# A change to a kernel

A Trainium2 kernel in raw Bass for eight cores. Each change is traced through the code before it is run; then its result is given, and at the end why.

## The inputs

From the reference program:

~~~python
kernel_name = 'mk_adaln_d1_jaxref_1024_08621f'
def setup_inputs(seed: int = 0):
    np.random.seed(seed)
    _w = jnp.asarray
    def _L0_attn_setup():
        import jax, jax.numpy as jnp
        import numpy as np
        B, L, D = (8, 4096, 1024)
        EPS = 1e-05
        key = jax.random.key(seed)
        ks = jax.random.split(key, 8)
        s = 0.02
        return {'x': jax.random.normal(ks[0], (B, L, D), dtype=jnp.float32), 'decay': jnp.full((D,), 0.9, dtype=jnp.float32), 'Wr': jax.random.normal(ks[1], (D, D), dtype=jnp.float32) * s, 'br': jnp.zeros((D,), dtype=jnp.float32), 'Wg': jax.random.normal(ks[2], (D, D), dtype=jnp.float32) * s, 'bg': jnp.zeros((D,), dtype=jnp.float32), 'Wo': jax.random.normal(ks[3], (D, D), dtype=jnp.float32) * s, 'bo': jnp.zeros((D,), dtype=jnp.float32), 'ln_w': jnp.ones((D,), dtype=jnp.float32), 'ln_b': jnp.zeros((D,), dtype=jnp.float32)}
    _L0_attn_in = _L0_attn_setup()
    def _L0_ffn_setup():
        import jax, jax.numpy as jnp
        import numpy as np
        BITS = 8
        LORA_RANK = 16
        LORA_ALPHA = 32
        SCALING = LORA_ALPHA / LORA_RANK
        def fake_quant_weight(w, bits=BITS):
            qmax = 2.0 ** (bits - 1) - 1
            scale = jnp.max(jnp.abs(w)) / qmax
            wq = jnp.clip(jnp.round(w / scale), -qmax - 1, qmax) * scale
            return w + jax.lax.stop_gradient(wq - w)
        def qat_lora_linear(x, W, b, A, B):
            Wq = fake_quant_weight(W)
            base = jnp.einsum('bsi,oi->bso', x, Wq) + b
            lora = jnp.einsum('bsr,or->bso', jnp.einsum('bsi,ri->bsr', x, A), B)
            return base + SCALING * lora
        key = jax.random.key(seed)
        ks = jax.random.split(key, 9)
        d, f = (1024, 4096)
        s_in = 1.0 / np.sqrt(d)
        s_ff = 1.0 / np.sqrt(f)
        return {'hidden_states': jax.random.normal(ks[0], (4, 2048, d), jnp.float32), 'W_fc': jax.random.normal(ks[1], (f, d), jnp.float32) * s_in, 'b_fc': jnp.zeros((f,), jnp.float32), 'A_fc': jax.random.normal(ks[2], (LORA_RANK, d), jnp.float32) * s_in, 'B_fc': jnp.zeros((f, LORA_RANK), jnp.float32), 'W_proj': jax.random.normal(ks[3], (d, f), jnp.float32) * s_ff, 'b_proj': jnp.zeros((d,), jnp.float32), 'A_proj': jax.random.normal(ks[4], (LORA_RANK, f), jnp.float32) * s_ff, 'B_proj': jnp.zeros((d, LORA_RANK), jnp.float32)}
    _L0_ffn_in = _L0_ffn_setup()
    _L0_c = _w((lambda *s: np.random.randn(*s).astype(np.float32) * 0.05)(16, 1024))
    _L0_wmod = _w((lambda *s: np.random.randn(*s).astype(np.float32) * 0.05)(1024, 6 * 1024) * (1024 ** -0.5))
    _d = {
        "L0_attn_x": _L0_attn_in["x"],
        "L0_attn_decay": _L0_attn_in["decay"],
        "L0_attn_Wr": _L0_attn_in["Wr"],
        "L0_attn_br": _L0_attn_in["br"],
        "L0_attn_Wg": _L0_attn_in["Wg"],
        "L0_attn_bg": _L0_attn_in["bg"],
        "L0_attn_Wo": _L0_attn_in["Wo"],
        "L0_attn_bo": _L0_attn_in["bo"],
        "L0_attn_ln_w": _L0_attn_in["ln_w"],
        "L0_attn_ln_b": _L0_attn_in["ln_b"],
        "L0_ffn_W_fc": _L0_ffn_in["W_fc"],
        "L0_ffn_b_fc": _L0_ffn_in["b_fc"],
        "L0_ffn_A_fc": _L0_ffn_in["A_fc"],
        "L0_ffn_B_fc": _L0_ffn_in["B_fc"],
        "L0_ffn_W_proj": _L0_ffn_in["W_proj"],
        "L0_ffn_b_proj": _L0_ffn_in["b_proj"],
        "L0_ffn_A_proj": _L0_ffn_in["A_proj"],
        "L0_ffn_B_proj": _L0_ffn_in["B_proj"],
        "L0_c": _L0_c,
        "L0_wmod": _L0_wmod,
    }
    _x0 = _d["L0_attn_x"]
    _d["L0_attn_x"] = jax.random.normal(jax.random.fold_in(jax.random.key(seed), 1), (16, 2048, 1024), dtype=_x0.dtype)
    del _x0
    return _d
~~~

## The kernel

This version passes the check below. Parts that the changes do not touch are left out, as marked.

~~~python
import numpy as np
import concourse.bass as bass
import concourse.mybir as mybir
from concourse.bass_utils import run_bass_kernel_spmd
F32 = mybir.dt.float32
BF16 = mybir.dt.bfloat16
AF = mybir.ActivationFunctionType
ALU = mybir.AluOpType
AX = mybir.AxisListType
D = 1024
FF = 4096
NB = 2
L = 2048
KC = D // 128
FC = FF // 128
R = 16
EPS = 1e-5
RND = 12582912.0
NCH = L // 128
LAG = 2
NR = 6
WO_AT, LN2_AT, T2_AT, LF_AT, FC_AT = 4, 18, 30, 34, 36
LP_AT, PR_AT, OUT_AT = 69, 71, 104
LN_AT, TG_AT, Z_AT = 92, 106, 112
Q_AT = 10
def build_program():
    nc = bass.Bass("TRN2", target_bir_lowering=False)
    x_d = nc.dram_tensor("x", [NB, L, D], F32, kind="ExternalInput")
    c_d = nc.dram_tensor("cvec", [NB, D], F32, kind="ExternalInput")
    wmod_d = nc.dram_tensor("wmod", [D, 6 * D], F32, kind="ExternalInput")
    decay_d = nc.dram_tensor("decay", [D], F32, kind="ExternalInput")
    wr_d = nc.dram_tensor("Wr", [D, D], F32, kind="ExternalInput")
    br_d = nc.dram_tensor("br", [D], F32, kind="ExternalInput")
    wg_d = nc.dram_tensor("Wg", [D, D], F32, kind="ExternalInput")
    bg_d = nc.dram_tensor("bg", [D], F32, kind="ExternalInput")
    wo_d = nc.dram_tensor("Wo", [D, D], F32, kind="ExternalInput")
    bo_d = nc.dram_tensor("bo", [D], F32, kind="ExternalInput")
    lnw_d = nc.dram_tensor("ln_w", [D], F32, kind="ExternalInput")
    lnb_d = nc.dram_tensor("ln_b", [D], F32, kind="ExternalInput")
    wfc_d = nc.dram_tensor("W_fc", [FF, D], F32, kind="ExternalInput")
    bfc_d = nc.dram_tensor("b_fc", [FF], F32, kind="ExternalInput")
    afc_d = nc.dram_tensor("A_fc", [R, D], F32, kind="ExternalInput")
    Bfc_d = nc.dram_tensor("B_fc", [FF, R], F32, kind="ExternalInput")
    wpr_d = nc.dram_tensor("W_proj", [D, FF], F32, kind="ExternalInput")
    bpr_d = nc.dram_tensor("b_proj", [D], F32, kind="ExternalInput")
    apr_d = nc.dram_tensor("A_proj", [R, FF], F32, kind="ExternalInput")
    Bpr_d = nc.dram_tensor("B_proj", [D, R], F32, kind="ExternalInput")
    out_d = nc.dram_tensor("out", [NB, L, D], F32, kind="ExternalOutput")
    wqfc_h = nc.dram_tensor("wqfc_h", [FC, 128, D], BF16)
    wqpr_h = nc.dram_tensor("wqpr_h", [FC, 128, D], BF16)
    A = nc.alloc_sbuf_tensor
    wrT = A("wrT", [128, KC * D], BF16)
    wgT = A("wgT", [128, KC * D], BF16)
    woT = A("woT", [128, NB * KC * D], BF16)
    gb_rep = A("gb_rep", [128, NB * D], F32)
# ... lines 56 to 70 left out
    ps_sc = nc.alloc_psum_tensor("ps_sc", [128, 512], F32)
    ps_t = nc.alloc_psum_tensor("ps_t", [128, 512], F32)
    ps_f = nc.alloc_psum_tensor("ps_f", [128, 1024], F32)
    ps_p = nc.alloc_psum_tensor("ps_p", [128, 2048], F32)
    ps_tb = ps_t[:].bitcast(BF16)
    S = nc.alloc_semaphore
    DF, OM, BR, BG, LW, LB = 0, 8, 16, 24, 32, 40
    Z, ONE, RNDC = vecs[:, 48:49], vecs[:, 49:50], vecs[:, 50:51]
    NRND, IOT, EPSC = vecs[:, 51:52], vecs[:, 52:53], vecs[:, 53:54]
    MFC, IFC, MPR, IPR = (vecs[:, 54 + i:55 + i] for i in range(4))
    IFC2, IPR2 = vecs[:, 58:59], vecs[:, 59:60]
    cm_p0 = [nc.sbuf_tensor("woF", [128, KC * D], F32),
             nc.sbuf_tensor("wst", [128, 4 * D], F32),
             nc.sbuf_tensor("wmodf", [128, 4 * D], F32),
             nc.sbuf_tensor("mod_sb", [2, 6 * D], F32),
             nc.sbuf_tensor("brow", [64, D], F32),
             nc.sbuf_tensor("bo_keep", [128, D], F32),
             nc.sbuf_tensor("bp_keep", [128, D], F32),
             nc.sbuf_tensor("cT", [128, 2 * KC], F32),
             nc.sbuf_tensor("sel", [2, 256], F32),
             nc.sbuf_tensor("meanb", [128, 128], F32)]
# ... lines 92 to 104 left out
    WS = [(wg_d, wgT), (wr_d, wrT), (wo_d, woF)]
    MB = [ps_sc[0:2, :], ps_t[0:2, :], ps_f[0:2, 0:512], ps_f[0:2, 512:1024]]
    NVL = 10
# ... lines 108 to 126 left out
    def setup_gpsimd(gp):
        gp.wait_ge(s_one, 1)
        gp.iota(IOT, pattern=[[0, 1]], base=0, channel_multiplier=1, allow_small_or_imprecise_dtypes=True)
        gp.iota(id_f[:], pattern=[[1, 128]], base=0, channel_multiplier=0,
                allow_small_or_imprecise_dtypes=True).then_inc(s_iota, 1)
        for b in range(NB):
            gp.dma_start(cT[:, b * KC:(b + 1) * KC],
                         c_d.ap()[b:b + 1, :].rearrange("o (c p) -> p (o c)", p=128),
                         allow_slow_non_contiguous=True).then_inc(s_vld, 16)
        for q in range(3 * KC):
            if q >= 2:
# ... lines 138 to 142 left out
            if q == 1:
                for o, d in ((DF, decay_d), (BR, br_d), (BG, bg_d), (LW, lnw_d), (LB, lnb_d)):
                    gp.dma_start(vecs[:, o:o + 8], col(d), allow_slow_non_contiguous=True).then_inc(s_vld, 16)
                gp.dma_start(bfc_fm[:], col(bfc_d), allow_slow_non_contiguous=True).then_inc(s_vld, 16)
                gp.dma_start(brow[0:1, :], rowv(bo_d)).then_inc(s_vld, 16)
                gp.dma_start(brow[32:33, :], rowv(bpr_d)).then_inc(s_vld, 16)
# ... lines 149 to 245 left out
    def setup_scalar(sc):
# ... lines 247 to 262 left out
        sc.wait_ge(s_ltr, 1)
        sc.activation(afcT[:], ps_f[:, 0:KC * R], AF.Identity, bias=Z).then_inc(s_lev, 1)
        sc.wait_ge(s_ltr, 2)
        sc.activation(aprT[:], ps_f[:, 512:1024], AF.Identity, bias=Z).then_inc(s_lev, 1)
        for q in range(10):
            dst = bfcT[0:R, q * 512:(q + 1) * 512] if q < 8 else bprT[0:R, (q - 8) * 512:(q - 7) * 512]
            sc.wait_ge(s_ltr, q + 3)
            sc.activation(dst, ps_f[0:R, (q % 2) * 512:(q % 2 + 1) * 512], AF.Identity,
                          bias=vecs[0:R, 48:49]).then_inc(s_lev, 1)
    def setup_tensor(te):
# ... lines 273 to 296 left out
        for hh in range(2):
            o = ps_p[:, hh * 512:(hh + 1) * 512]
            for k in range(KC):
                te.matmul(o, lnbb[:, k * 128:(k + 1) * 128], woF[:, k * D + hh * 512:k * D + (hh + 1) * 512],
                          start=(k == 0), stop=False)
            te.matmul(o, ones1[0:1, :], brow[0:1, hh * 512:(hh + 1) * 512], start=False, stop=True)
        for hh in range(2):
            mm = te.matmul(ps_p[:, 1024 + hh * 512:1024 + (hh + 1) * 512], ones1[32:33, :],
                           brow[32:33, hh * 512:(hh + 1) * 512], start=True, stop=True)
            if hh == 1:
                mm.then_inc(s_bop, 1)
# ... lines 308 to 323 left out
        for b in range(NB):
# ... lines 325 to 328 left out
            for gi, off in enumerate((2 * D, 5 * D)):
                for hh in range(2):
                    mm = te.matmul(ps_p[:, gi * 1024 + hh * 512:gi * 1024 + (hh + 1) * 512],
                                   sel[:, b * 128:(b + 1) * 128],
                                   mod_sb[:, off + hh * 512:off + (hh + 1) * 512], start=True, stop=True)
                    if gi == 1 and hh == 1:
                        mm.then_inc(s_gar, 1)
        te.wait_ge(s_lld, 32)
        for k in range(KC):
            tr = te.transpose(ps_f[:, k * R:(k + 1) * R], wst[0:R, k * 128:(k + 1) * 128], id_f[0:R, 0:R])
            if k == KC - 1:
                tr.then_inc(s_ltr, 1)
        for j in range(FC):
            tr = te.transpose(ps_f[:, 512 + j * R:512 + (j + 1) * R], wst[32:32 + R, j * 128:(j + 1) * 128],
                              id_f[32:32 + R, 32:32 + R])
            if j == FC - 1:
                tr.then_inc(s_ltr, 1)
        te.wait_ge(s_bld, 16 * 40)
        for q in range(10):
            te.wait_ge(s_lev, q + 1)
            for jj in range(4):
                tr = te.transpose(ps_f[0:R, (q % 2) * 512 + jj * 128:(q % 2) * 512 + (jj + 1) * 128],
                                  lst_b[:, (4 * q + jj) * R:(4 * q + jj + 1) * R], id_f[:])
                if jj == 3:
# ... lines 353 to 361 left out
    UV, YH = 4096, 2048
# ... lines 363 to 390 left out
    s_gx, s_gs, s_gv, s_gd, s_gm, s_gn, s_gt, s_ge = (
        S("s_gx"), S("s_gs"), S("s_gv"), S("s_gd"), S("s_gm"), S("s_gn"), S("s_gt"), S("s_ge"))
    s_zmm, s_zev, s_uv = S("s_zmm"), S("s_zev"), S("s_uv")
    s_qml, s_qld, s_qout = ([S(f"{n}{i}") for i in range(2)] for n in ("s_qml", "s_qld", "s_qout"))
    s_wl = [S(f"s_wl{i}") for i in range(NR)]
# ... lines 396 to 402 left out
    s_lf, s_sf, s_lp, s_sp = S("s_lf"), S("s_sf"), S("s_lp"), S("s_sp")
    s_fmm, s_gelu, s_pmm, s_pev, s_oa, s_out = (
        S("s_fmm"), S("s_gelu"), S("s_pmm"), S("s_pev"), S("s_oa"), S("s_out"))
    def yi(k, b):
        return 8 * (k // 4) + 4 * b + k % 4
    def granules(po):
        f = lambda p: max(0, min(64, (p - Q_AT) * 64 // 88))
        return range(f(po), f(po + 1))
    def gran_src(g):
        if g < FC:
            return wfc_d.ap()[g * 128:(g + 1) * 128, :]
        r, qf = (g - FC) // 4, (g - FC) % 4
        return wpr_d.ap()[r * 128:(r + 1) * 128, qf * D:(qf + 1) * D]
    def gate_sync(sy, c):
        for b in range(NB):
            g = 2 * c + b
            if c:
                sy.wait_ge(s_gn, g - 1)
            if g:
                sy.wait_ge(s_gx, 16 * g)
            sy.dma_start(xg[:, b * D:(b + 1) * D],
                         x_d.ap()[b, c * 128:(c + 1) * 128, :]).then_inc(s_gx, 16)
    def out_x_sync(sy, c):
        for b in range(NB):
            g, o = 2 * c + b, (c % 2) * 2 + b
            if c >= 2:
                sy.wait_ge(s_out, 16 * (g - 3))
            if g:
                sy.wait_ge(s_xl, 16 * g)
            sy.dma_start(x1[:, o * D:(o + 1) * D],
                         x_d.ap()[b, c * 128:(c + 1) * 128, :]).then_inc(s_xl, 16)
    def store_sync(sy, c, b):
        g, o = 2 * c + b, (c % 2) * 2 + b
        sy.wait_ge(s_oa, 2 * (g + 1))
        if g:
            sy.wait_ge(s_out, 16 * g)
        sy.dma_start(out_d.ap()[b, c * 128:(c + 1) * 128, :], x1[:, o * D:(o + 1) * D]).then_inc(s_out, 16)
# ... lines 440 to 454 left out
    def max_sync(sy, g):
        if g >= 2:
            sy.wait_ge(s_red, 2 * (g - 1))
            sy.wait_ge(s_qml[g % 2], 16 * (g // 2))
        sy.dma_start(qload[:, (g % 2) * D:(g % 2 + 1) * D], gran_src(g)).then_inc(s_qml[g % 2], 16)
    def q_load_sync(sy, g):
        if g >= 2:
            sy.wait_ge(s_wq, g - 1)
            sy.wait_ge(s_qld[g % 2], 16 * (g // 2))
        else:
            sy.wait_ge(s_red, 128)
            sy.wait_ge(s_qml[g], 16 * 32)
        sy.dma_start(qload[:, (g % 2) * D:(g % 2 + 1) * D], gran_src(g)).then_inc(s_qld[g % 2], 16)
    def q_store_sync(sy, g):
        sy.wait_ge(s_qev, g + 1)
        if g >= 2:
            sy.wait_ge(s_qout[g % 2], 16 * (g // 2))
        src = qst[:, (g % 2) * D:(g % 2 + 1) * D]
        if g < FC:
            sy.dma_start(wqfc_h.ap()[g, :, :], src).then_inc(s_qout[g % 2], 16)
        else:
            r, qf = (g - FC) // 4, (g - FC) % 4
            sy.dma_start(wqpr_h.ap()[8 * qf:8 * (qf + 1), :, 128 * r:128 * (r + 1)].rearrange("j p c -> p j c"),
                         src.rearrange("p (j c) -> p j c", j=8)).then_inc(s_qout[g % 2], 16)
    def main_sync(sy):
        gate_sync(sy, 0)
        for w in range(NCH + LAG):
            c = w - LAG
            for po in range(128):
                if po == LN_AT and w + 1 < NCH:
                    gate_sync(sy, w + 1)
                if w == 0 and po == 0:
# ... lines 487 to 500 left out
                if po == 0:
                    out_x_sync(sy, c)
                if FC_AT - 6 <= po < FC_AT - 6 + 64:
                    ring_sync(sy, c, po - FC_AT + 6)
                if po == OUT_AT + 8:
                    store_sync(sy, c, 0)
                    store_sync(sy, c, 1)
        sy.wait_ge(s_out, 16 * 2 * NCH)
    def hist_gpsimd(gp, t):
        h0 = (t // 128 % 3) * YH + (t % 128) * 16
        gp.wait_ge(s_y, 2 * (t + 1))
        if t >= 384 and t % 128 == 0:
            gp.wait_ge(s_wo, 2 * (t // 128 - 2))
        gp.tensor_scalar(y_fm[:, h0:h0 + 16].rearrange("p (s x) -> p s x", s=2),
                         y_s[:, 64 * (t % 4):64 * (t % 4) + 64].rearrange("p (s x) -> p s x", s=2)[:, :, 17:32:2],
                         1.0, None, op0=ALU.mult).then_inc(s_hist, 1)
    def uv_gpsimd(gp, c, e):
        n = 8 * c + e
        uv3 = uv_st[:, (c % 2) * UV:(c % 2 + 1) * UV].rearrange("p (t x) -> p t x", x=32)
        cu = 16 * (e // 4) + 2 * (e % 4)
        gp.wait_ge(s_zev, n + 1)
        for b in range(NB):
            gp.tensor_scalar(uv3[:, :, cu + 8 * b], zt[:, (n % 2) * 256 + b * 128:(n % 2) * 256 + (b + 1) * 128],
# ... lines 524 to 531 left out
    def x_bias_gpsimd(gp, c, b):
        g, o = 2 * c + b, (c % 2) * 2 + b
        gp.wait_ge(s_xl, 16 * (g + 1))
        gp.tensor_tensor(x1[:, o * D:(o + 1) * D], x1[:, o * D:(o + 1) * D], bo_rep[:, b * D:(b + 1) * D],
                         op=ALU.add).then_inc(s_xa, 1)
    def x_bias2_gpsimd(gp, c, b):
        g, o = 2 * c + b, (c % 2) * 2 + b
        gp.wait_ge(s_an, g + 1)
        gp.tensor_tensor(x1[:, o * D:(o + 1) * D], x1[:, o * D:(o + 1) * D], bp_rep[:, b * D:(b + 1) * D],
                         op=ALU.add).then_inc(s_xb, 1)
    def out_add_gpsimd(gp, c, i):
        b, hh, o = i // 2, i % 2, (c % 2) * 2 + i // 2
        xs = x1[:, o * D + hh * 512:o * D + (hh + 1) * 512]
        gp.wait_ge(s_pev, 4 * c + i + 1)
        gp.wait_ge(s_xb, 2 * c + b + 1)
        gp.tensor_tensor(xs, xs, tmpo[:, (i % 2) * 512:(i % 2 + 1) * 512], op=ALU.add).then_inc(s_oa, 1)
    def main_gpsimd(gp):
        for e in range(KC):
            uv_gpsimd(gp, 0, e)
        for w in range(NCH + LAG):
            c = w - LAG
            for po in range(128):
                if w < NCH:
                    hist_gpsimd(gp, 128 * w + po)
                if Z_AT < po <= Z_AT + KC and w + 1 < NCH:
                    uv_gpsimd(gp, w + 1, po - Z_AT - 1)
                if c < 0:
                    continue
# ... lines 560 to 565 left out
    def var_vector(ve, st):
        ve.tensor_tensor(st[:, 2:11:8], st[:, 0:9:8], st[:, 0:9:8], op=ALU.mult)
        ve.drain()
        ve.tensor_tensor(st[:, 3:12:8], st[:, 1:10:8], st[:, 2:11:8], op=ALU.subtract)
    def rstd_vector(ve, st):
        ve.reciprocal(st[:, 4:13:8], st[:, 6:15:8])
        ve.drain()
        for b in range(NB):
            ve.tensor_scalar(st[:, 8 * b + 5:8 * b + 6], st[:, 8 * b:8 * b + 1], st[:, 8 * b + 4:8 * b + 5], -1.0,
                             op0=ALU.mult, op1=ALU.mult)
    def gate_var_vector(ve, c):
        ve.wait_ge(s_gs, 2 * c + 2)
        var_vector(ve, sg)
        ve.drain().then_inc(s_gv, 1)
    def gate_rstd_vector(ve, c):
        ve.wait_ge(s_gd, c + 1)
        rstd_vector(ve, sg)
        ve.drain().then_inc(s_gm, 1)
    def ln2_var_vector(ve, c):
        ve.wait_ge(s_as, 2 * c + 2)
        var_vector(ve, sa_)
        ve.drain().then_inc(s_av, 1)
    def ln2_rstd_vector(ve, c):
        ve.wait_ge(s_ad, c + 1)
        rstd_vector(ve, sa_)
        ve.drain().then_inc(s_am, 1)
    def y_var_vector(ve, c):
        var_vector(ve, sy_)
        ve.drain().then_inc(s_yv, 1)
    def y_rstd_vector(ve, c):
        ve.wait_ge(s_yd, c + 1)
        ve.reciprocal(sy_[:, 4:13:8], sy_[:, 6:15:8])
        ve.drain()
    def max_vector(ve, h):
        g, hh = h // 2, h % 2
        ve.wait_ge(s_qml[g % 2], 16 * (g // 2 + 1))
        ve.tensor_reduce(mx[:, 2:3], qload[:, (g % 2) * D + hh * 512:(g % 2) * D + (hh + 1) * 512], axis=AX.X,
                         op=ALU.max, apply_absolute_value=True)
        ve.drain()
        cl = 0 if g < FC else 1
        ve.tensor_tensor(mx[:, cl:cl + 1], mx[:, cl:cl + 1], mx[:, 2:3], op=ALU.max).then_inc(s_red, 1)
        ve.drain()
# ... lines 608 to 624 left out
    def round_vector(ve, g):
        iscale = IFC if g < FC else IPR
        q = qload[:, (g % 2) * D:(g % 2 + 1) * D]
        ve.wait_ge(s_qld[g % 2], 16 * (g // 2 + 1))
        ve.tensor_scalar(q, q, iscale, RND, op0=ALU.mult, op1=ALU.add).then_inc(s_qr, 1)
    def gram_vector(ve, c, b):
        o = 8 * b
        ve.wait_ge(s_wo, 2 * c + b + 1)
        ve.tensor_tensor(gjunk[:], ps_t[:, 0:128], id_f[:], op=ALU.mult)
        ve.tensor_scalar(sy_[:, o:o + 1], ps_t[:, 128:129], 1.0 / D, None, op0=ALU.mult)
        ve.drain()
        ve.tensor_reduce(sy_[:, o + 7:o + 8], gjunk[:], axis=AX.X, op=ALU.add).then_inc(s_gr, 1)
        ve.drain()
        ve.tensor_scalar(sy_[:, o + 1:o + 2], sy_[:, o + 7:o + 8], 1.0 / D, None, op0=ALU.mult)
        ve.drain()
    def att_vector(ve, c, i):
        b, hh, o = i // 2, i % 2, (c % 2) * 2 + i // 2
        xs = x1[:, o * D + hh * 512:o * D + (hh + 1) * 512]
        ve.wait_ge(s_xa, 2 * c + b + 1)
        ve.scalar_tensor_tensor(xs, ps_p[:, i * 512:(i + 1) * 512], sy_[:, 8 * b + 4:8 * b + 5], xs,
                                op0=ALU.mult, op1=ALU.add).then_inc(s_wev, 1)
    def out_vector(ve, c, i):
        b, hh = i // 2, i % 2
        ve.wait_ge(s_pmm, FC * (c + 1))
        if 4 * c + i >= 2:
            ve.wait_ge(s_oa, 4 * c + i - 1)
        ve.tensor_tensor(tmpo[:, (i % 2) * 512:(i % 2 + 1) * 512], ps_p[:, i * 512:(i + 1) * 512],
                         gb_rep[:, b * D + hh * 512:b * D + (hh + 1) * 512], op=ALU.mult).then_inc(s_pev, 1)
# ... lines 653 to 673 left out
    def main_vector(ve):
# ... lines 675 to 686 left out
        ve.drain().then_inc(s_y, 2)
        for w in range(NCH + LAG):
            c = w - LAG
            for po in range(128):
                if 0 < w < NCH or (w == 0 and po):
                    step_vector(ve, 128 * w + po)
                if po == LN_AT + 5 and w + 1 < NCH:
                    gate_var_vector(ve, w + 1)
                if po == LN_AT + 7 and w + 1 < NCH:
                    gate_rstd_vector(ve, w + 1)
                if w == 0:
# ... lines 698 to 706 left out
                if c < 0:
                    continue
                if po in (WO_AT + 4, WO_AT + 8):
                    gram_vector(ve, c, (po - WO_AT - 4) // 4)
                if po == WO_AT + 9:
                    y_var_vector(ve, c)
                if po == WO_AT + 11:
                    y_rstd_vector(ve, c)
                if WO_AT + 12 <= po < WO_AT + 16:
                    att_vector(ve, c, po - WO_AT - 12)
                if po == LN2_AT + 5:
                    ln2_var_vector(ve, c)
# ... lines 719 to 723 left out
    def sums_scalar(sc, src, st, b):
        sc.activation(junk[:], src, AF.Identity, bias=Z, scale=1.0 / D, accum_out=st[:, 8 * b:8 * b + 1])
        sc.drain()
        sc.activation(junk[:], src, AF.Square, bias=Z, scale=1.0 / 32.0,
                      accum_out=st[:, 8 * b + 1:8 * b + 2])
    def gate_sums_scalar(sc, c, b):
        sc.wait_ge(s_gx, 16 * (2 * c + b + 1))
        sums_scalar(sc, xg[:, b * D:(b + 1) * D], sg, b)
        sc.drain().then_inc(s_gs, 1)
    def gate_sd_scalar(sc, c):
        sc.wait_ge(s_gv, c + 1)
        sc.activation(sg[:, 6:15:8], sg[:, 3:12:8], AF.Sqrt, bias=EPSC).then_inc(s_gd, 1)
    def y_sd_scalar(sc, c):
        sc.wait_ge(s_yv, c + 1)
        sc.activation(sy_[:, 6:15:8], sy_[:, 3:12:8], AF.Sqrt, bias=EPSC).then_inc(s_yd, 1)
    def ln2_sd_scalar(sc, c):
        sc.wait_ge(s_av, c + 1)
        sc.activation(sa_[:, 6:15:8], sa_[:, 3:12:8], AF.Sqrt, bias=EPSC).then_inc(s_ad, 1)
    def gate_norm_scalar(sc, c, b):
        sc.wait_ge(s_gm, c + 1)
        if c:
            sc.wait_ge(s_gt, 2 * c + b - 1)
        sc.activation(tmg[:, b * D:(b + 1) * D], xg[:, b * D:(b + 1) * D], AF.Identity,
                      scale=sg[:, 8 * b + 4:8 * b + 5], bias=sg[:, 8 * b + 5:8 * b + 6]).then_inc(s_gn, 1)
    def gate_evac_scalar(sc, c, b):
        sc.wait_ge(s_gt, 2 * c + b + 1)
        if c:
            sc.wait_ge(s_zmm, KC * c)
            sc.wait_ge(s_uv, KC * c)
        for k in range(KC):
            ac = sc.activation(actG[:, k * 256 + b * 128:k * 256 + (b + 1) * 128], ps_tb[:, k * 128:(k + 1) * 128],
                               AF.Identity, scale=modc[:, 2 * k + b:2 * k + b + 1],
                               bias=modc[:, 16 + 2 * k + b:17 + 2 * k + b])
            if k == KC - 1:
                ac.then_inc(s_ge, 1)
    def gate_z_scalar(sc, c, e):
        n = 8 * c + e
        sc.wait_ge(s_zmm, n + 1)
        if n >= 2:
            sc.wait_ge(s_uv, n - 1)
        sc.activation(zt[:, (n % 2) * 256:(n % 2 + 1) * 256], ps_f[:, (e % 2) * 512:(e % 2) * 512 + 256],
                      AF.Sigmoid, bias=vecs[:, BG + e:BG + e + 1]).then_inc(s_zev, 1)
    def round_scalar(sc, g):
        sc.wait_ge(s_qr, g + 1)
        if g >= 2:
            sc.wait_ge(s_qtr, g - 1)
        sc.activation(qb[:, (g % 2) * D:(g % 2 + 1) * D], qload[:, (g % 2) * D:(g % 2 + 1) * D], AF.Identity,
                      bias=NRND).then_inc(s_wq, 1)
    def round_evac_scalar(sc, g):
        sc.wait_ge(s_qtr, g + 1)
        if g >= 2:
            sc.wait_ge(s_qout[g % 2], 16 * (g // 2))
        sc.activation(qst[:, (g % 2) * D:(g % 2 + 1) * D], ps_tb, AF.Identity, bias=Z).then_inc(s_qev, 1)
    def ln2_sums_scalar(sc, c, b):
        o = (c % 2) * 2 + b
        sc.wait_ge(s_wev, 4 * c + 2 * b + 2)
        sums_scalar(sc, x1[:, o * D:(o + 1) * D], sa_, b)
        sc.drain().then_inc(s_as, 1)
    def ln2_norm_scalar(sc, c, b):
        o = (c % 2) * 2 + b
        sc.wait_ge(s_am, c + 1)
        if c:
            sc.wait_ge(s_at, 2 * c + b - 1)
        sc.activation(tma[:, b * D:(b + 1) * D], x1[:, o * D:(o + 1) * D], AF.Identity,
                      scale=sa_[:, 8 * b + 4:8 * b + 5], bias=sa_[:, 8 * b + 5:8 * b + 6]).then_inc(s_an, 1)
    def ln2_evac_scalar(sc, c, b):
        sc.wait_ge(s_at, 2 * c + b + 1)
        if c:
            sc.wait_ge(s_fmm, FC * c)
        for k in range(KC):
            ac = sc.activation(actT[:, k * 256 + b * 128:k * 256 + (b + 1) * 128], ps_tb[:, k * 128:(k + 1) * 128],
                               AF.Identity, scale=modc[:, 32 + 2 * k + b:33 + 2 * k + b],
                               bias=modc[:, 48 + 2 * k + b:49 + 2 * k + b])
            if k == KC - 1:
                ac.then_inc(s_ae, 1)
    def lora_fc_scalar(sc, c):
        sc.wait_ge(s_lf, c + 1)
        if c:
            sc.wait_ge(s_fmm, FC * c)
        for q in range(4):
            ac = sc.activation(sfc[32 * q:32 * q + R, :], ps_t[32 * q:32 * q + R, 0:256], AF.Identity,
                               scale=vecs[32 * q:32 * q + R, 58:59], bias=vecs[32 * q:32 * q + R, 48:49])
            if q == 3:
                ac.then_inc(s_sf, 1)
    def lora_pr_scalar(sc, c):
        sc.wait_ge(s_lp, c + 1)
        if c:
            sc.wait_ge(s_pmm, FC * c)
        for q in range(4):
            ac = sc.activation(spr[32 * q:32 * q + R, :], ps_t[32 * q:32 * q + R, 0:256], AF.Identity,
                               scale=vecs[32 * q:32 * q + R, 59:60], bias=vecs[32 * q:32 * q + R, 48:49])
            if q == 3:
                ac.then_inc(s_sp, 1)
    def gelu_scalar(sc, c, j):
        sc.wait_ge(s_fmm, FC * c + j + 1)
        if j == 0:
            if c:
                sc.wait_ge(s_pmm, FC * c)
            else:
                sc.wait_ge(s_qout[0], 16 * 32)
                sc.wait_ge(s_qout[1], 16 * 32)
        sc.activation(h3[:, j * 256:(j + 1) * 256], ps_f[:, (j % 2) * 512:(j % 2) * 512 + 256], AF.Gelu,
                      scale=MFC, bias=bfc_fm[:, j:j + 1]).then_inc(s_gelu, 1)
    def main_scalar(sc):
        for b in range(NB):
            gate_sums_scalar(sc, 0, b)
        gate_sd_scalar(sc, 0)
        for b in range(NB):
            gate_norm_scalar(sc, 0, b)
        for b in range(NB):
            gate_evac_scalar(sc, 0, b)
        for e in range(KC):
            gate_z_scalar(sc, 0, e)
        for w in range(NCH + LAG):
            c = w - LAG
            for po in range(128):
                if w == 1:
                    for g in granules(po - 3):
                        round_scalar(sc, g)
                    for g in granules(po - 5):
                        round_evac_scalar(sc, g)
                if w + 1 < NCH:
                    if po in (LN_AT + 1, LN_AT + 3):
                        gate_sums_scalar(sc, w + 1, (po - LN_AT - 1) // 2)
                    if po == LN_AT + 6:
                        gate_sd_scalar(sc, w + 1)
                    if po in (LN_AT + 8, LN_AT + 10):
                        gate_norm_scalar(sc, w + 1, (po - LN_AT - 8) // 2)
                    if po in (TG_AT, TG_AT + 2):
                        gate_evac_scalar(sc, w + 1, (po - TG_AT) // 2)
                    if Z_AT <= po < Z_AT + KC:
                        gate_z_scalar(sc, w + 1, po - Z_AT)
                if c < 0:
                    continue
                if po == WO_AT + 10:
                    y_sd_scalar(sc, c)
                if po in (LN2_AT, LN2_AT + 2):
                    ln2_sums_scalar(sc, c, (po - LN2_AT) // 2)
                if po == LN2_AT + 6:
                    ln2_sd_scalar(sc, c)
                if po in (LN2_AT + 8, LN2_AT + 10):
                    ln2_norm_scalar(sc, c, (po - LN2_AT - 8) // 2)
                if po in (T2_AT, T2_AT + 2):
                    ln2_evac_scalar(sc, c, (po - T2_AT) // 2)
                if po == LF_AT:
                    lora_fc_scalar(sc, c)
                if FC_AT <= po < FC_AT + FC:
                    gelu_scalar(sc, c, po - FC_AT)
                if po == LP_AT:
                    lora_pr_scalar(sc, c)
    def step_tensor(te, t):
        prev = 64 * ((t - 1) % 4)
        for k in range(KC):
            if k % 4 == 0:
                te.wait_ge(s_y, 2 * t - 1 + k // 4)
            yk = prev + 32 * (k // 4) + 16 + 2 * (k % 4) + 1
            for h in (1, 0):
                for j in range(4):
                    mm = te.matmul(ps_sc[32 * j:32 * j + 2 + 2 * h, 0:128],
                                   y_s[:, yk - 16 * h:yk + 9:8],
                                   wrT[:, k * D + 256 * j + 128 * h:k * D + 256 * j + 128 * (h + 1)],
                                   start=(k == 0 and h == 1), stop=(k == KC - 1 and h == 0),
                                   skip_group_check=True)
                    if k == KC - 1 and h == 0 and j == 3:
                        mm.then_inc(s_mm, 1)
    def gate_tr_tensor(te, c, b):
        te.wait_ge(s_gn, 2 * c + b + 1)
        if b:
            te.wait_ge(s_ge, 2 * c + 1)
        elif c > LAG:
            te.wait_ge(s_sp, c - LAG)
        elif c == 2:
            te.wait_ge(s_qev, 64)
        elif c:
            te.wait_ge(s_ge, 2 * c)
        for k in range(KC):
            tr = te.transpose(ps_tb[:, k * 128:(k + 1) * 128],
                              tmg[:, b * D + k * 128:b * D + (k + 1) * 128], id_b[:])
            if k == KC - 1:
                tr.then_inc(s_gt, 1)
    def gate_z_tensor(te, c, e):
        n = 8 * c + e
        if e == 0:
            te.wait_ge(s_ge, 2 * c + 2)
            if c > LAG:
                te.wait_ge(s_gelu, FC * (c - LAG))
        if n >= 2:
            te.wait_ge(s_zev, n - 1)
        for k in range(KC):
            mm = te.matmul(ps_f[:, (e % 2) * 512:(e % 2) * 512 + 256],
                           wgT[:, k * D + e * 128:k * D + (e + 1) * 128], actG[:, k * 256:(k + 1) * 256],
                           start=(k == 0), stop=(k == KC - 1))
            if k == KC - 1:
                mm.then_inc(s_zmm, 1)
    def scale_tensor(te):
        te.wait_ge(s_red, 128)
        te.wait_ge(s_ge, 4)
        te.transpose(ps_t[0:1, 0:128], mx[:, 0:1], id_f[:])
        te.transpose(ps_t[0:1, 128:256], mx[:, 1:2], id_f[:]).then_inc(s_qft, 1)
        te.wait_ge(s_qfv, 1)
        te.matmul(ps_t[:, 256:260], ones1[0:1, :], mx[0:1, 4:8], start=True, stop=True).then_inc(s_qfb, 1)
    def round_tensor(te, g):
        te.wait_ge(s_wq, g + 1)
        if g:
            te.wait_ge(s_qev, g)
        else:
            te.wait_ge(s_qbc, 1)
        for k in range(KC):
            tr = te.transpose(ps_tb[:, k * 128:(k + 1) * 128],
                              qb[:, (g % 2) * D + k * 128:(g % 2) * D + (k + 1) * 128], id_b[:])
            if k == KC - 1:
                tr.then_inc(s_qtr, 1)
    def wo_tensor(te, c, b, u):
        if u == 0:
            te.wait_ge(s_hist, 128 * (c + 1))
            if b:
                te.wait_ge(s_gr, 2 * c + 1)
            else:
                te.wait_ge(s_ge, 2 * min(c + LAG + 1, NCH))
                if c:
                    te.wait_ge(s_pev, 4 * c)
                    te.wait_ge(s_sp, c)
        for k in (2 * u, 2 * u + 1):
            h0 = (c % 3) * YH + yi(k, b)
            yk = y_fm[:, h0:h0 + 16 * 127 + 1:16]
            for hh in range(2):
                te.matmul(ps_p[:, (2 * b + hh) * 512:(2 * b + hh + 1) * 512], yk,
                          woT[:, (b * KC + k) * D + hh * 512:(b * KC + k) * D + (hh + 1) * 512],
                          start=(k == 0), stop=(k == KC - 1), skip_group_check=True)
            te.matmul(ps_t[:, 0:128], yk, yk, start=(k == 0), stop=False, skip_group_check=True)
            mm = te.matmul(ps_t[:, 128:129], yk, onesb[:, 0:1], start=False, stop=(k == KC - 1),
                           skip_group_check=True)
            if k == KC - 1:
                mm.then_inc(s_wo, 1)
    def ln2_tr_tensor(te, c, b):
        te.wait_ge(s_an, 2 * c + b + 1)
        if b:
            te.wait_ge(s_ae, 2 * c + 1)
        else:
            te.wait_ge(s_gr, 2 * c + 2)
        for k in range(KC):
            tr = te.transpose(ps_tb[:, k * 128:(k + 1) * 128],
                              tma[:, b * D + k * 128:b * D + (k + 1) * 128], id_b[:])
            if k == KC - 1:
                tr.then_inc(s_at, 1)
    def lora_fc_tensor(te, c):
        te.wait_ge(s_ae, 2 * c + 2)
        for k in range(KC):
            mm = te.matmul(ps_t[32 * (k % 4):32 * (k % 4) + R, 0:256], afcT[:, k * R:(k + 1) * R],
                           actT[:, k * 256:(k + 1) * 256], start=(k < 4), stop=(k >= 4))
            if k == KC - 1:
                mm.then_inc(s_lf, 1)
    def fc_tensor(te, c, j):
        n = 64 * c + j
        te.wait_ge(s_wl[n % NR], 16 * (n // NR + 1))
        if j == 0:
            te.wait_ge(s_sf, c + 1)
            te.wait_ge(s_zev, KC * min(c + LAG + 1, NCH))
        if FC * c + j >= 2:
            te.wait_ge(s_gelu, FC * c + j - 1)
        o = ps_f[:, (j % 2) * 512:(j % 2) * 512 + 256]
        for k in range(KC):
            te.matmul(o, wring[:, (n % NR) * D + k * 128:(n % NR) * D + (k + 1) * 128],
                      actT[:, k * 256:(k + 1) * 256], start=(k == 0), stop=False)
        te.matmul(o, bfcT[:, j * 128:(j + 1) * 128], sfc[:], start=False, stop=True).then_inc(s_fmm, 1)
    def lora_pr_tensor(te, c):
        te.wait_ge(s_gelu, FC * (c + 1))
        te.wait_ge(s_sf, c + 1)
        for j in range(FC):
            mm = te.matmul(ps_t[32 * (j % 4):32 * (j % 4) + R, 0:256], aprT[:, j * R:(j + 1) * R],
                           h3[:, j * 256:(j + 1) * 256], start=(j < 4), stop=(j >= FC - 4))
            if j == FC - 1:
                mm.then_inc(s_lp, 1)
    def proj_tensor(te, c, j):
        n = 64 * c + FC + j
        te.wait_ge(s_wl[n % NR], 16 * (n // NR + 1))
        if j == 0:
            te.wait_ge(s_wev, 4 * (c + 1))
            te.wait_ge(s_gelu, FC * (c + 1))
        if j == FC - 1:
            te.wait_ge(s_sp, c + 1)
        for b in range(NB):
            for hh in range(2):
                mm = te.matmul(ps_p[:, (2 * b + hh) * 512:(2 * b + hh + 1) * 512],
                               h3[:, j * 256 + b * 128:j * 256 + (b + 1) * 128],
                               wring[:, (n % NR) * D + hh * 512:(n % NR) * D + (hh + 1) * 512],
                               start=(j == 0), stop=False, skip_group_check=True)
        if j == FC - 1:
            for b in range(NB):
                for hh in range(2):
                    mm = te.matmul(ps_p[:, (2 * b + hh) * 512:(2 * b + hh + 1) * 512],
                                   spr[:, b * 128:(b + 1) * 128], bprT[:, hh * 512:(hh + 1) * 512],
                                   start=False, stop=True, skip_group_check=True)
        mm.then_inc(s_pmm, 1)
    def main_tensor(te):
        for b in range(NB):
            gate_tr_tensor(te, 0, b)
        for e in range(KC):
            gate_z_tensor(te, 0, e)
        for w in range(NCH + LAG):
            c = w - LAG
            for po in range(128):
                if 0 < w < NCH or (w == 0 and po):
                    step_tensor(te, 128 * w + po)
                if w == 1:
                    if po == 1:
                        scale_tensor(te)
                    for g in granules(po - 5):
                        round_tensor(te, g)
                if w + 1 < NCH:
                    if po in (TG_AT, TG_AT + 2):
                        gate_tr_tensor(te, w + 1, (po - TG_AT) // 2)
                    if Z_AT <= po < Z_AT + KC:
                        gate_z_tensor(te, w + 1, po - Z_AT)
                if c < 0:
                    continue
                if WO_AT <= po < WO_AT + 8:
                    wo_tensor(te, c, (po - WO_AT) // 4, (po - WO_AT) % 4)
                if po in (T2_AT, T2_AT + 2):
                    ln2_tr_tensor(te, c, (po - T2_AT) // 2)
                if po == LF_AT:
                    lora_fc_tensor(te, c)
                if FC_AT <= po < FC_AT + FC:
                    fc_tensor(te, c, po - FC_AT)
                if po == LP_AT:
                    lora_pr_tensor(te, c)
                if PR_AT <= po < PR_AT + FC:
                    proj_tensor(te, c, po - PR_AT)
    with nc.Block() as blk:
        blk.sync(main_sync)
        blk.gpsimd(main_gpsimd)
        blk.vector(main_vector)
        blk.scalar(main_scalar)
        blk.tensor(main_tensor)
    return nc
def _slice_inputs(inputs, core):
    b0 = NB * core
    m = {
        "x": np.ascontiguousarray(inputs["L0_attn_x"][b0:b0 + NB]),
        "cvec": np.ascontiguousarray(inputs["L0_c"][b0:b0 + NB]),
        "wmod": inputs["L0_wmod"],
        "decay": inputs["L0_attn_decay"],
        "Wr": inputs["L0_attn_Wr"], "br": inputs["L0_attn_br"],
        "Wg": inputs["L0_attn_Wg"], "bg": inputs["L0_attn_bg"],
        "Wo": inputs["L0_attn_Wo"], "bo": inputs["L0_attn_bo"],
        "ln_w": inputs["L0_attn_ln_w"], "ln_b": inputs["L0_attn_ln_b"],
        "W_fc": inputs["L0_ffn_W_fc"], "b_fc": inputs["L0_ffn_b_fc"],
        "A_fc": inputs["L0_ffn_A_fc"], "B_fc": inputs["L0_ffn_B_fc"],
        "W_proj": inputs["L0_ffn_W_proj"], "b_proj": inputs["L0_ffn_b_proj"],
        "A_proj": inputs["L0_ffn_A_proj"], "B_proj": inputs["L0_ffn_B_proj"],
    }
    return {k: np.ascontiguousarray(v) for k, v in m.items()}
def kernel(**inputs):
    nc = build_program()
    in_maps = [_slice_inputs(inputs, i) for i in range(8)]
    res = run_bass_kernel_spmd(nc, in_maps, core_ids=list(range(8)))
    return np.concatenate([np.asarray(r["out"]) for r in res.results], axis=0)
~~~

## The check

Each version is built for the chip and then run in the instruction-level simulator with its race detector on. The run must end, and the outputs must be finite and agree with the reference within bounds. A version can fail by a data race, a semaphore race, a deadlock, NaN or inf, wrong values, a read of memory that it has not written, or a refusal by the build. The simulator fills memory that was never written with NaN and refuses most reads of bytes that still belong to an earlier tile.

## Change 1, to the kernel above

~~~diff
--- before.py
+++ after.py
@@ -1015,6 +1015,20 @@
                                    spr[:, b * 128:(b + 1) * 128], bprT[:, hh * 512:(hh + 1) * 512],
                                    start=False, stop=True, skip_group_check=True)
         mm.then_inc(s_pmm, 1)
+    def spare_at(w, po):
+        if not 0 <= w < NCH:
+            return False
+        if w < LAG:
+            return 4 <= po < Z_AT - 1 or po >= Z_AT + KC + 2
+        return po < WO_AT or WO_AT + 8 <= po < T2_AT or LP_AT + 2 + FC <= po < TG_AT or po >= Z_AT + KC + 2
+    def spare_tensor(te, w, po):
+        te.wait_ge(s_zev, KC * min(w + 1 + (po >= Z_AT), NCH))
+        n = w - LAG + (po >= FC_AT)
+        if n > 0:
+            te.wait_ge(s_gelu, FC * n)
+        for i in range(3):
+            te.matmul(ps_f[:, 512:1024], wgT[:, i * 128:(i + 1) * 128], wrT[:, i * 512:(i + 1) * 512],
+                      start=True, stop=True)
     def main_tensor(te):
         for b in range(NB):
             gate_tr_tensor(te, 0, b)
@@ -1025,6 +1039,8 @@
             for po in range(128):
                 if 0 < w < NCH or (w == 0 and po):
                     step_tensor(te, 128 * w + po)
+                if spare_at(w, po):
+                    spare_tensor(te, w, po)
                 if w == 1:
                     if po == 1:
                         scale_tensor(te)
~~~

### Trace

1. The diff, hunk by hunk.
 - Hunk 1 adds `spare_at(w, po)`, which is pure Python.
 - It also adds `spare_tensor`: waits on `s_zev` and `s_gelu`, then three matmuls reading `wgT` columns 0..383 and `wrT` columns 0..1535. They write `ps_f[:, 512:1024]` and carry no increment.
 - Hunk 2 calls it in `main_tensor` after `step_tensor` and before the wave's other tensor work.

2. Operand legality. The stationary operand is `wgT[:, i*128:(i+1)*128]`, [128,128] BF16. The moving operand is `wrT[:, i*512:(i+1)*512]`, [128,512] BF16. The output is [128,512] F32, 2048 bytes per partition. The PSUM tensors take 1+1+2+4 = 8 banks, and `ps_f` columns 512..1023 are its second bank, so each output fills exactly one bank. The Trainium skill's PSUM page allows at most one bank per matmul, which this meets.

3. Who writes the operands? `gate_z_tensor` reads all of `wgT` and `step_tensor` reads all of `wrT`, under the same names, and gate z for chunk 0 and steps 1..3 are already issued before the first spare at w=0, po=4. No printed main-block line writes either tensor. Their setup loads are in omitted lines, but the bytes are the same ones already consumed.

4. Who else touches the second bank of `ps_f` in the main block?
 - Writers: `gate_z_tensor` for odd e, and `fc_tensor` for odd j, both on the tensor queue.
 - Readers: `gate_z_scalar` for odd e and `gelu_scalar` for odd j, both on ScalarE.
 - The printed vector functions read `ps_p` and `ps_t`; `step_vector` is omitted.
 ScalarE's setup evacuations of `ps_f` precede the chunk 0 evacuations on the same ScalarE stream, which the first spare waits for.

5. Can a spare overwrite a gate z result before ScalarE reads it? The wait is `s_zev >= KC * min(w + 1 + (po >= Z_AT), NCH)`.
 - w=0, po=4: 8, all chunk 0 evacuations, which were issued in the prelude.
 - w=0, po=122: 16. Chunk 1 was issued at po 112..119, so every evacuation is finished.
 - w=7, po=12: 64, chunks 0..7; chunk 7 was issued in wave 6.
 - w=15, po=122: min(17,16)=16, giving 128, the final total. At w=15 no new chunk is issued.
 At po 112..121 no spare is issued: for w<2 the range stops at po 110 and restarts at 122; for w>=2 it stops at 105 and restarts at 122. The gate-z hazard is closed by this wait.

6. Can a spare overwrite an fc result before gelu reads it? Here `n = w - LAG + (po >= FC_AT)`.
 - w=0 and w=1: n is at most 0, and no fc has been issued.
 - w=2, po 12..29: n=0, and chunk 0 fc starts only at po 36.
 - w=2, po=103: n=1, the wait is 32, covering all chunk 0 gelus.
 - w=3, po=0: n=1, again 32.
 - w=15, po=122: n=14, 448, chunks 0..13, with c=13 issued at po 36..67.
 For w>=2 the windows are po 0..3, 12..29, 103..105 and 122..127, none inside 36..67. So no accumulation group of fc is open, and every earlier read is complete.

7. Does a spare disturb data read later? The next user of the bank is either gate z e=1 or fc j=1, and each begins with `start=(k == 0)` true, overwriting its columns. The Trainium skill's TensorE page says matmuls start and complete in program order, so the spare's writes land before them. ScalarE reads only after `s_zmm` or `s_fmm` from the later matmul's completion. The extra columns 768..1023 that spares fill are read by nobody.

8. Does the spare's `start=True` clear another group's bits? The zero region is its own bank. Groups open across po values are those of `wo_tensor` (`ps_p`, `ps_t`) and of `proj_tensor` (`ps_p`), in other banks; they run at po 4..11 and 71..102, outside the w>=2 windows anyway. The `ps_sc` group ends inside `step_tensor`. Gate z and fc groups end with `stop` in the same call, so a group check finds nothing pending in this bank.

9. Can the new waits block work that must raise them? Most risky is po=122, requiring all eight evacuations of chunk w+1.
 - The last, n=8(w+1)+7, waits `s_zmm >= n+1`, already issued on PE, and `s_uv >= n-1`, reached by GpSimd with e=5 of that chunk.
 - That call follows `hist_gpsimd` at po = 112+1+5 = 118, which needs `s_y >= 2*(t+1)` for t=128w+118.
 - PE has already issued `step_tensor` through po 122, so vector can reach it. Step 118 depends on no PE instruction after the spare.
 For w=0 the history is t=118, s_y 238; the same offsets hold at w=8 and w=14. At w=15 chunk 16 does not exist and the cap leaves a value already passed.

10. Other queues ahead of those evacuations. ScalarE at po 106..119 waits on gate statistics (vector po 97 and 99), on transposes (PE po 106, 108) and on gate z, all issued before PE po 122. GpSimd out-adds depend on `s_pev`, which depends on `s_pmm` of the projection ending at PE po 102. Some bodies are omitted, including the out-add placement and part of `uv_gpsimd`; nothing printed makes them need a later PE instruction.

11. The other waits for deadlock. For po<112, `s_zev` 8(w+1) concerns chunk w, whose matmuls were issued in wave w-1; its uv needs only history of that wave, already issued. At po=103 the gelu value 32(c+1) was already required by `proj_tensor` j=0 at po 71. At w=1, po=4 follows `scale_tensor` at po 1, and the spare asks 16 from wave 0, independent of scale or rounding. No cycle appears.

12. Semaphores. `s_zev` and `s_gelu` are incremented only by ScalarE, one at a time in its FIFO order, and are not cleared in printed code. Threshold waits therefore name one increment each. Three successive spare writes to the same bank are tensor against tensor, full array, in order.

13. Weighing. The riskiest access is the po>=122 write over the bank that ScalarE has just been evacuating; `s_zev >= KC * min(w + 2, NCH)` closes it, and the po 118 history dependency keeps that wait satisfiable. The gelu case closes with `s_gelu >= FC * n`. The remaining risk lies in omitted lines. The forecast is a pass.

Verdict before the run: it passes the check (chance of passing: 93 in 100).

### Result

The version passed the check. It also gave the right result on a Trainium2 chip.

## Why change 1 passed

A near version failed with a data race:

~~~text
PsumBankConflict: PSUM bank conflict (core 0): Activation READ(ps_f) and the earlier PE WRITE(ps_f) both use PSUM bank 3, partitions 0-31, and nothing orders them: the earlier instruction is PE instruction #8803 and engine Activation is only synchronized with PE instructions through #8541.
Prior Instruction I-44796 :  PE Matmult out=[dt.float32@ps_f_set+512:[[1024, 128], [1, 512]]] in=[dt.bfloat16@wrT_set+1024:[[8192, 128], [1, 512]], dt.bfloat16@wgT_set+256:[[8192, 128], [1, 128]]] start_tensor_calc=True stop_tensor_calc=True tile_size=(128, 128) tile_position=(0, 0) 
[cut]
~~~

From that version to this one:

~~~diff
--- before.py
+++ after.py
@@ -1022,8 +1022,9 @@
             return 4 <= po < Z_AT - 1 or po >= Z_AT + KC + 2
         return po < WO_AT or WO_AT + 8 <= po < T2_AT or LP_AT + 2 + FC <= po < TG_AT or po >= Z_AT + KC + 2
-    def spare_tensor(te, w):
-        te.wait_ge(s_zev, KC * (min(w + 1, NCH - 1)))
-        if w > LAG:
-            te.wait_ge(s_gelu, FC * (w - LAG))
+    def spare_tensor(te, w, po):
+        te.wait_ge(s_zev, KC * min(w + 1 + (po >= Z_AT), NCH))
+        n = w - LAG + (po >= FC_AT)
+        if n > 0:
+            te.wait_ge(s_gelu, FC * n)
         for i in range(3):
             te.matmul(ps_f[:, 512:1024], wgT[:, i * 128:(i + 1) * 128], wrT[:, i * 512:(i + 1) * 512],
@@ -1040,5 +1041,5 @@
                     step_tensor(te, 128 * w + po)
                 if spare_at(w, po):
-                    spare_tensor(te, w)
+                    spare_tensor(te, w, po)
                 if w == 1:
                     if po == 1:
~~~

The easiest place to break is the spare write at `po >= Z_AT + KC + 2` = 122. `gate_z_tensor` has just filled `ps_f` for chunk w+1 at po 112 to 119, and ScalarE reads odd e from columns 512 up, the spare's bank. PE order does not hold the spare behind that read. `te.wait_ge(s_zev, KC * min(w + 1 + (po >= Z_AT), NCH))` does: at w=0, po=122 it asks 16, all evacuations of chunks 0 and 1.

The near version asked `KC * (min(w + 1, NCH - 1))` = 8 there, only chunk 0. Its message names ps_f+512 with wrT+1024 and wgT+256: the spare with i=2, against an Activation read. PE #8803 minus #8541 is 262, which is four steps of 64 matmuls plus two spares of three. The pair is therefore likely the e=7 read of chunk 1 against the spare at po 123 of w=0. The old cap also asked 120 in wave 15, so the spare's own wait did not cover chunk 15 at po 0 to 3 and 12 to 29; whether the left-out `step_vector` orders those places through the recurrence is not shown (not run).

The deciding rule, that an engine's PSUM access must be ordered against another engine's in one bank and 32-partition quadrant, comes from the message; the Trainium skill's PSUM page agrees. The `s_gelu` wait adds nothing: `proj_tensor` already waits for the same count at po 71.

The trace in hindsight. The forecast was right. Step 5 decided it with 16 at w=0, po=122, and step 9 showed that this wait can be met. Step 10 has a false place: "ScalarE at po 106..119 waits on gate statistics". Those waits are at po 98 (`s_gv`) and 100, 102 (`s_gm`); at 106 to 119 it waits on `s_gt`, `s_zmm` and `s_uv`. The conclusion survives, since these places are earlier still. Steps 4, 9 and 10 leaned on left-out bodies, such as `step_vector` and the `s_uv` increment in `uv_gpsimd`; the run's end settles the doubt about deadlock, and the clean detector the doubt about another accessor.

To carry over. When filler matmuls write a PSUM bank that another engine evacuates, recount the evacuation wait on both sides of the point in the loop where the next chunk's results enter that bank, and at the last chunk's cap.
